# A change to a kernel

A Trainium2 kernel in raw Bass. Each change is traced through the code before it is run; then its result is given, and at the end why.

## The inputs

From the reference program:

~~~python
kernel_name = 'mk_decoder_preln_d1_seqx_r4_af5c03'
~~~

The reference program's inputs, by name, type and shape:

~~~text
x: float32 [8, 256, 512]
ctx_2048: float32 [8, 256, 512]
L0_attn_Wq: float32 [512, 512]
L0_attn_Wkv: float32 [512, 512]
L0_attn_Wo: float32 [512, 512]
L0_attn_bo: float32 [512]
L0_xattn_ssm_kernel: float32 [32, 512]
L0_xattn_D: float32 [32]
L0_ffn_gate_w: float32 [64, 512]
L0_ffn_e_bias: float32 [64]
L0_ffn_w1: float32 [64, 256, 512]
L0_ffn_w2: float32 [64, 512, 256]
L0_ffn_shared_up_w: float32 [1024, 512]
L0_ffn_shared_down_w: float32 [512, 1024]
~~~

## The kernel

This version passes the check below. Parts that the changes do not touch are left out, as marked.

~~~python
import numpy as np
from contextlib import ExitStack
import concourse.bass as bass
from concourse import mybir
P = 128
B, S, D = 8, 256, 512
T = B * S
NT = T // P
DC = D // P
H, KVH, HD = 16, 8, 32
NEG = -1e9
WIN, GLOB = 128, 64
# ... lines 13 to 15 left out
SH, SD = 32, 8
NPAIR = 36
E, K, NG, TKG, CAP, I = 64, 6, 8, 4, 128, 256
SHD = 1024
# ... lines 20 to 27 stand in the diff
        for name, bank in names:
            assert name not in self.at, name
# ... lines 30 to 32 left out
        self.after = [a + times * b for a, b in zip(before, per)]
    def bank(self, name):
        return self.at[name][0]
    def free(self, name, i=0):
        bank, n = self.at[name]
        return (self.before[bank] + n + 1) + i * self.per[bank]
    def drained(self, name, i=0):
        return self.free(name, i) + 1
    def all_drained(self, bank):
        return self.after[bank] + 1
    def filled(self, name, i=0):
        bank, n = self.at[name]
        return (self.before[bank] + n + 1) + i * self.per[bank]
def program(nc, a, out):
    f32, u32 = mybir.dt.float32, mybir.dt.uint32
    ALU, ACT, AX = mybir.AluOpType, mybir.ActivationFunctionType, mybir.AxisListType
    V, G, A, TE = nc.vector, nc.gpsimd, nc.scalar, nc.tensor
    ds = bass.ds
    toep = nc.dram_tensor("toeplitz_rows", (SH, P + D), f32, kind="Internal").ap()
    xrows = nc.dram_tensor("token_rows", (ROWS, XW), f32, kind="Internal").ap()
    ctx = ExitStack()
    with ctx:
        def sb(name, shape, dt=f32):
            return ctx.enter_context(nc.sbuf_tensor(name, shape, dt))
        def sem(name):
            return ctx.enter_context(nc.semaphore(name))
        X = sb("residual", [P, NT, D])
        QT2 = sb("features_T", [P, DC, T])
        x3T = QT2
        ident = sb("ident", [P, P])
        stats1 = sb("stats1", [P, 4, 6])
        meanvar1 = sb("meanvar1", [P, 4, 2])
        rstd1 = sb("rstd1", [P, 4])
        stats = sb("stats", [P, NT, 6])
        meanvar = sb("meanvar", [P, NT, 2])
        rstd = sb("rstd", [P, NT])
        minus_half = sb("minus_half", [P, NT])
# ... lines 70 to 77 left out
        tile_rows = sb("tile_rows", [P, 2])
# ... lines 79 to 82 left out
        def carve(shape, at=None, rows=P):
            n = int(np.prod(shape))
            if at is not None:
                place[0] = at
            v = arena[0:rows, place[0]:place[0] + n]
            place[0] += n
            assert place[0] <= AREA, place[0]
            if len(shape) > 1:
                names = "abcde"[:len(shape)]
                v = v.rearrange(f"p ({' '.join(names)}) -> p {' '.join(names)}",
                                **{c: s for c, s in zip(names, shape)})
            return v
# ... lines 95 to 97 left out
        bo = carve([D])
        rope = carve([2, 2, HD])
        bias = carve([KVH, QB, P])
        xln = carve([4, D])
        xl2 = xln
# ... lines 103 to 114 left out
        msum = carve([PAIRS, DC, 2])
        vmean = carve([2, 4, B])
# ... lines 117 to 122 stand in the diff
        oT = carve([4, 2 * QB * 64])
        mean_out = xln[:, 0, :]
        NTR = 4
        tring = carve([NTR, D], at=0)
        cring = carve([NTR, DC * B, 12])
        O2 = carve([DC, B, S])
        kvb = carve([NTR, DC * B, NPAIR], at=11904)
# ... lines 130 to 137 stand in the diff
        sdT = carve([SHD // P, D])
        gwT = carve([DC, E])
# ... lines 140 to 146 stand in the diff
        t3 = carve([NT, E])
        t4 = carve([NT, E])
# ... lines 149 to 156 left out
        key = carve([T // 2])
# ... lines 158 to 162 left out
        hid = carve([2, SHD // P, D], at=0)
        UE, NY = 8, 4
        GROUP = 2 * UE
# ... lines 166 to 177 left out
        ps = ctx.enter_context(nc.psum_tensor("ps", [P, NBANK, 512], f32))
        full = [sem(f"bank{k}_filled") for k in range(NBANK)]
        empt = [sem(f"bank{k}_drained") for k in range(NBANK)]
        w_loaded = sem("attention_weights_loaded")
        tables_loaded = sem("rope_bias_wo_loaded")
        tile_loaded = [sem(f"x_tile{u}_loaded") for u in range(4)]
        x_loaded = sem("x_loaded")
# ... lines 185 to 192 left out
        bo_added = sem("bo_added")
# ... lines 194 to 204 left out
        head_loaded = [sem(f"head_slot{k}_loaded") for k in range(NTR)]
        kv_ready = sem("kv_products_ready")
        qx_ready = sem("q_cyclic_ready")
        ffnw_loaded = sem("ffn_weights_loaded")
        conv_filled = [sem(f"head_slot{k}_multiplied") for k in range(NTR)]
# ... lines 210 to 216 stand in the diff
        x3_written = [sem(f"x3_slot{k}_written") for k in range(NX)]
        score_ready = sem("exp_logits_ready")
        sel_ready = sem("selection_ready")
# ... lines 220 to 236 left out
        upper_written = sem("upper_result_rows_begun")
# ... lines 238 to 282 left out
        for part in ("xT", "qk", "kqT"):
# ... lines 284 to 286 left out
        for i in range(PAIRS):
            names = []
            pair_fills(i)
# ... lines 290 to 298 stand in the diff
        for c in range(2):
            names += [(("up", c, j), j % 4) for j in range(SHD // P)]
            names += [(("dn", c, j), 4 + j) for j in range(4)]
        names += [(("idxT",), 0)]
        FS = Fills(FC.after, names)
# ... lines 304 to 314 stand in the diff
            load(wq, "wq", w_loaded)
            load(wkv, "wkv", w_loaded)
# ... lines 317 to 322 left out
            for s in (*empt, *conv_used, *conv_filled, *y_filled, *y_ready, hsq_ready):
                sp.sem_inc(s, 1)
            sp.sem_inc(scatter_landed, 5)
            sp.sem_inc(conv_done, 2)
# ... lines 327 to 335 stand in the diff
            sp.dma_start(xrows[T:ROWS, D:XW], zeros[:, 0:E]).then_inc(zero_written, 16)
            sp.wait_ge(pad_ready, 1)
            sp.dma_start(toep[:], kpad[:]).then_inc(toep_written, 16)
            sp.wait_ge(full[FA1.bank(("vmid",))], FA1.filled(("vmid",)))
            sp.wait_ge(toep_written, 16)
            toep_v = bass.AP(toep.tensor, 1, [[P + D, SH], [1, P], [1, D]])
            with sp.Fori(0, SH // NTR) as i:
                for s in range(NTR):
                    sp.wait_ge(conv_filled[s], i + 1)
                    sp.wait_ge(toep_written, 16)
                    sp.dma_start(tring[:, s:s + 1, :], toep_v[ds(i * NTR + s, 1), :, :].rearrange("h p d -> p h d"))\
# ... lines 347 to 359 stand in the diff
                if s == 6:
# ... lines 361 to 367 stand in the diff
                load_expert(s, 0)
            with sp.Fori(1, E // UE) as i:
                for s in range(UE):
                    sp.wait_ge(scatter_begun, i * UE + (s - AHEAD + 1))
                    load_expert(s, i)
            sp.wait_ge(added, 16 * (E + len(TILE_LINKS)))
        @block.gpsimd
        def _(pool):
            G.memset(ident[:], 0.0)
            G.memset(minus_half[:], -0.5)
# ... lines 378 to 384 stand in the diff
            def ln1_rstd(i):
                for k, u in enumerate((slice(0, 2), slice(2, 4)) if i == 0 else (slice(0, 4),)):
                    pool.wait_ge(stats_ready, i + 1 + (k if i == 0 else 1))
# ... lines 388 to 395 stand in the diff
                        pool.wait_ge(empt[F.bank((f, m))], F.drained((f, m), n))
                    G.tensor_tensor(roped[:, m, :], by_cos[:, m, :], by_sin[:, m, :], ALU.add).then_inc(rope_ready, 1)
# ... lines 398 to 427 left out
            def pair_products(s, i):
# ... lines 429 to 432 left out
                rows = kvb[:, s, :, :].rearrange("p m (u n) -> p m u n", u=4)
# ... lines 434 to 444 left out
            def half_sums(s, i):
                pool.wait_ge(conv_used[s], i + 2)
                pv = prodb[:, s % 2, 2 * B:, :, :].rearrange("p m j k -> p (m j) k")
                G.tensor_tensor(halfsum[:, s % 2].rearrange("p m j k -> p (m j) k"), pv[:, :, 0:4], pv[:, :, 4:8],
                                ALU.add).then_inc(half_ready, 1)
            pair_products(0, 0)
            pair_products(1, 0)
# ... lines 452 to 478 stand in the diff
                    pool.wait_ge(empt[FS.bank(("up", c, j))], FS.drained(("up", c, j)))
# ... lines 480 to 494 left out
            G.tensor_tensor(W, W, cnt.unsqueeze(2).broadcast_to((P, NT, E)), ALU.mult)
# ... lines 496 to 502 stand in the diff
            def gather(s):
# ... lines 504 to 523 left out
            last = E // GROUP - 1
# ... lines 525 to 529 left out
            def group(j, more):
                tiles = 0
# ... lines 532 to 546 left out
        def _(act):
            def load(dst, name, s):
                act.dma_start(dst, a[name]).then_inc(s, 16)
            def evacuate(fills, name, i, dst, src, scale=None):
                bank = fills.bank(name)
                act.wait_ge(full[bank], fills.filled(name, i))
                kw = {} if scale is None else {"scale": scale}
                A.activation(dst, src, ACT.Copy, **kw).then_inc(empt[bank], 1)
            def quad(bank, rows=P):
                return ps[0:rows, bank, :].rearrange("p (c t) -> p c t", c=4)
# ... lines 557 to 578 left out
            def tokens_T(F, n):
                for u in range(4):
                    name = ("xT", u)
                    src = quad(F.bank(name))
                    if u == 2:
                        act.wait_ge(full[F.bank(name)], F.filled(name, n))
                        A.activation(xlnT[:, :, 1, 64:P], src[:, :, 0:64], ACT.Copy)
                        A.activation(xlnT[:, :, 1, 0:64], src[:, :, 64:P], ACT.Copy).then_inc(empt[F.bank(name)], 1)
                    else:
                        evacuate(F, name, n, xlnT[:, :, {0: 0, 1: 2, 3: 3}[u], :], src)
# ... lines 589 to 634 left out
            act.wait_ge(empt[FQ.bank(name)], FQ.drained(name))
# ... lines 636 to 638 left out
            load(ebias, "ebias", ffnw_loaded)
# ... lines 640 to 668 stand in the diff
                    evacuate(FE, ("xgT", s), i, xgT[:, s % 2, :, :], quad(FE.bank(("xgT", s))))
# ... lines 670 to 682 left out
        def _(dve):
# ... lines 684 to 723 left out
            def value_means(F, n):
                bank = F.bank(("vmean",))
                dve.wait_ge(full[bank], F.filled(("vmean",), n))
                V.tensor_scalar(vmean, ps[:, bank, 0:2 * B].rearrange("p (c b) -> p c b", c=2).unsqueeze(2)
                                .broadcast_to((P, 2, 4, B)), 1.0 / S, None, ALU.mult).then_inc(empt[bank], 1)
            def first_rows(F, n, j):
                bank = F.bank(("first", j))
# ... lines 731 to 737 stand in the diff
                bank = F.bank(("first", j))
                dve.wait_ge(empt[bank], F.drained(("first", j), n))
# ... lines 740 to 746 stand in the diff
                    dve.wait_ge(bo_added, i + 1)
# ... lines 748 to 772 stand in the diff
                    V.drain()
                    V.tensor_scalar(rstd1[:, first:end], meanvar1[:, first:end, 1], EPS, None, ALU.add)\
                     .then_inc(stats_ready, 1)
            def ln1(i):
# ... lines 777 to 783 stand in the diff
                V.drain()
                V.tensor_reduce(asum, xln, axis=AX.X, op=ALU.add, apply_absolute_value=True).then_inc(asum_ready, 1)
# ... lines 786 to 829 left out
            def attention(F, n, i, more):
# ... lines 831 to 867 left out
                else:
# ... lines 869 to 889 left out
                    project(F, "end", 1, i)
# ... lines 891 to 897 stand in the diff
                for t in range(first, end):
                    V.bn_aggr(meanvar[:, t, :], stats[:, t, :])
                V.drain()
                V.tensor_scalar(rstd[:, first:end], meanvar[:, first:end, 1], EPS, None, ALU.add).then_inc(stats2_ready, 1)
# ... lines 902 to 926 left out
            def head_products(s, i):
# ... lines 928 to 944 left out
                V.tensor_tensor(view(pr, 18, (32, 2 * M), (8, 2), (1, 2)), view(y, 3, (32, 2 * M), (1, 2), (16, 2)),
                                view(q, 0, (4, 2 * M), (0, 2), (1, 2)), ALU.mult).then_inc(conv_used[s], 1)
            def head_sums(s, i):
                dve.wait_ge(conv_used[s], i + 2)
                o = O2.rearrange("p l b s -> p (l b) s")[:, :, ds((i * NTR + s) * SD, SD)]
# ... lines 950 to 1013 stand in the diff
            V.drain()
# ... lines 1015 to 1175 left out
        def _(pe):
            def fill(fills, name, i=0):
                bank = fills.bank(name)
                pe.wait_ge(empt[bank], fills.free(name, i))
                return bank
# ... lines 1181 to 1189 left out
            def product(out_ap, pairs):
                for n, (lhsT, rhs) in enumerate(pairs):
                    ins = TE.matmul(out_ap, lhsT, rhs, start=(n == 0), stop=(n == len(pairs) - 1))
                return ins
            def keep_clock(bank, count):
                for k in range(count):
                    TE.matmul(ps[:, bank, :], ident[:], zeros[:], start=True, stop=True)
# ... lines 1197 to 1341 left out
            qk_T_out(FA0, 0)
# ... lines 1343 to 1358 stand in the diff
                        pe.wait_ge(empt[k], FQ.all_drained(k))
# ... lines 1360 to 1362 left out
                for c in range(DC):
                    ins = TE.transpose(ps[:, bank, c * P:(c + 1) * P], xl2[:, t % 4, c * P:(c + 1) * P], ident[:])
# ... lines 1365 to 1419 stand in the diff
                bank = fill(FC, ("selT", q))
                for k in range(4):
                    ins = TE.transpose(ps[:, bank, k * P:(k + 1) * P],
                                       sel[:, 4 * q + k, :, :].rearrange("p h e -> p (h e)"), ident[:])
# ... lines 1424 to 1434 stand in the diff
                for c in range(DC):
                    ins = TE.transpose(ps[:, bank, c * P:(c + 1) * P], xg[:, s, c * P:(c + 1) * P], ident[:])
                ins.then_inc(full[bank], 1)
            def hidden(s, i):
                pe.wait_ge(empt[FE.bank(("xgT", s))], FE.drained(("xgT", s), i))
                pe.wait_ge(wexp_loaded[s], i * 16 + 16)
                bank = fill(FE, ("h", s), i)
                for j in range(2):
                    ins = product(ps[:, bank, j * P:(j + 1) * P],
                                  [(wring[s][:, c * I + j * P:c * I + (j + 1) * P], xgT[:, s % 2, c, :])
                                   for c in range(DC)])
                ins.then_inc(full[bank], 1)
            def outputs(s, i):
                pe.wait_ge(hsq_ready, i * UE + (s + 2))
                pe.wait_ge(y_ready[(s - 2) % NY], i * (UE // NY) + ((s - 2) // NY + 2))
# ... lines 1450 to 1462 stand in the diff
                    b, half = (r - 9) // 3, (r - 9) % 3
# ... lines 1464 to 1466 left out
                    for k in range(4 * half, 4 * half + 4):
                        ins = TE.matmul(ps[:, 7, :], htile[:, k, :].rearrange("p (m b) -> p b m", b=2)[:, b, :], sdT[:, k, :],
# ... lines 1469 to 1480 stand in the diff
            for k in (4, 5):
                pe.wait_ge(empt[k], FS.all_drained(k))
            def experts(j, count, end=False):
                for r in range(1, count + 1):
                    if r < GROUP - 2 or not end:
                        tokens_T((r + 2) % UE, j * 2 + (r + 2) // UE)
                    if r < GROUP - 1 or not end:
# ... lines 1488 to 1495 stand in the diff
            experts(E // GROUP - 1, GROUP - 1, True)
def constants():
    f = np.float32
    half = HD // 2
# ... lines 1500 to 1549 left out
~~~

## The check

Each version is built for the chip and then run in the instruction-level simulator with its race detector on. The run must end, and the outputs must be finite and agree with the reference within bounds. A version can fail by a data race, a semaphore race, a deadlock, NaN or inf, wrong values, a read of memory that it has not written, or a refusal by the build. The simulator fills memory that was never written with NaN and refuses most reads of bytes that still belong to an earlier tile.

## Change 1, to the kernel above

~~~diff
--- before.py
+++ after.py
@@ -20,8 +20,10 @@
 ROWS = T + P
 XW = D + E
 EPS = 1e-5
-TILES3 = list(range(1, NT, 2)) + list(range(0, NT, 2))
+ODD, EVEN = list(range(1, NT, 2)), list(range(0, NT, 2))
 NBANK = 8
+def home(t):
+    return t % 2 * (NT // 2) + t // 2
 class Fills:
     def __init__(self, before, names, times=1):
         self.before, self.at, per = list(before), {}, [0] * NBANK
@@ -117,6 +119,8 @@
         asum = carve([4])
         edec = carve([4])
         cgate = carve([3])
+        by_parity = X[:].rearrange("p (g k) d -> p g k d", g=2)
+        rows_by_parity = lambda v: v.rearrange("(k g p) d -> p g k d", g=2, p=P)
         spare = QT2[:].rearrange("p c t -> p (c t)")
         kT = spare[:, 0:4 * 192].rearrange("p (b c t) -> p b c t", b=2, c=2)
         by_sin = spare[:, 3072:3072 + 3 * QK].rearrange("p (m d) -> p m d", m=3)
@@ -130,8 +134,9 @@
         qx = carve([NTR, DC * B, SD])
         prodb = carve([2, DC * B, 8, 8])
         halfsum = carve([2, 2 * B, 8, 4])
+        x3 = carve([4, D])
+        oeven, x3e = x3[:, 0:2, :], x3[:, 2:4, :]
         assert place[0] <= 25088
-        oeven = carve([NT // 2, D], at=11904)
         NW, AHEAD = 8, 6
         wfixed = carve([4, 2048], at=16896)
         suT = carve([DC, SHD])
@@ -140,7 +145,6 @@
         ebias = carve([E])
         tri = carve([64])
         NX = 4
-        x3 = carve([NX, D], at=0)
         W = carve([NT, E], at=9216)
         t1 = carve([NT, E])
         t2 = carve([NT, E])
@@ -210,7 +214,11 @@
         conv_used = [sem(f"head_slot{k}_products_taken") for k in range(NTR)]
         half_ready = sem("head_half_sums_ready")
         conv_done = sem("heads_convolved")
+        aside_filled = sem("even_tiles_transposed")
+        aside_drained = sem("even_tiles_evacuated")
         even_added = sem("even_tiles_added")
+        x3e_ready = sem("even_x3_ready")
+        x3e_written = sem("even_x3_written")
         stats3_ready = sem("ln3_stats_ready")
         rstd3_ready = sem("ln3_rstd_ready")
         x3_ready = [sem(f"x3_slot{k}_ready") for k in range(NX)]
@@ -290,9 +298,9 @@
             FA.append(Fills(FA[-1].after if FA else FA0.after, names))
         FA1 = FA[-1]
         FQ = Fills(FA1.after, [(("x2T", t), 4 + t % 4) for t in range(NT)])
-        names = [(("o", t), 4 * (t % 2) + t // 2 % 4) for t in sorted(range(NT), key=lambda t: t % 2)]
-        names += [(("x3T", t), 4 + k % 4) for k, t in enumerate(TILES3)]
-        names += [(("logit", 0), 2), (("logit", 1), 3)]
+        names = [(("o", t), 4 + k % 4) for k, t in enumerate(ODD)]
+        names += [(("x3T", t), 4 + k % 4) for k, t in enumerate(ODD)]
+        names += [(("logit", 0), 3), (("logit", 1), 3)]
         names += [(("selT", q), 4 + q) for q in range(2)]
         FC = Fills(FQ.after, names)
         names = []
@@ -304,11 +312,17 @@
         FE = Fills(FS.after, [(("xgT", s), s % 2) for s in range(UE)] + [(("h", s), 2 + s % 2) for s in range(UE)]
                    + [(("tile_up", k), 6) for k in range(2)] + [(("tile_dn",), 7)],
                    E // UE)
+        HEAD_LOOPS = SH // NTR - 4
+        ASIDE = {19: ("o", 0), 20: ("o", 1), 21: ("o", 2), 22: ("o", 3),
+                 28: ("x", 0), 29: ("x", 1), 30: ("x", 2), 31: ("x", 3)}
+        aside_turn = {h: k for k, h in enumerate(sorted(ASIDE))}
+        def aside_banks(h):
+            return 4 * (h % 2) + 2, 4 * (h % 2) + 3
         block = ctx.enter_context(nc.Block())
         @block.sync
         def _(sp):
             for u in range(4):
-                sp.dma_start(X[:, u, :], a["x"][u * P:(u + 1) * P, :]).then_inc(tile_loaded[u], 16)
+                sp.dma_start(X[:, home(u), :], a["x"][u * P:(u + 1) * P, :]).then_inc(tile_loaded[u], 16)
             def load(dst, name, s):
                 sp.dma_start(dst, a[name]).then_inc(s, 16)
             sp.wait_ge(tile_loaded[1], 16)
@@ -327,9 +341,10 @@
             sp.wait_ge(tables_loaded, 16 * 4)
             for i in range(1, PAIRS):
                 if i > 1:
-                    sp.wait_ge(x_loaded, i * 16 - 16)
-                sp.dma_start(X[:, i * 4:i * 4 + 4, :],
-                             a["x"][i * (4 * P):(i + 1) * (4 * P), :].rearrange("(t p) d -> p t d", p=P)).then_inc(x_loaded, 16)
+                    sp.wait_ge(x_loaded, i * 32 - 32)
+                for g in range(2):
+                    sp.dma_start(by_parity[:, g, 2 * i:2 * i + 2, :],
+                                 rows_by_parity(a["x"])[:, g, 2 * i:2 * i + 2, :]).then_inc(x_loaded, 16)
             sp.wait_ge(consts_ready, 1)
             sp.dma_start(out[T:ROWS, :], zeros[:]).then_inc(zero_written, 16)
             sp.dma_start(xrows[T:ROWS, 0:D], zeros[:]).then_inc(zero_written, 16)
@@ -347,13 +362,15 @@
                       .then_inc(head_loaded[s], 16)
                     sp.dma_start(cring[:, s, :, :].rearrange("p m i -> p (m i)"),
                                  a["ctxE"][ds((i * NTR + s) * P, P), :]).then_inc(head_loaded[s], 16)
-            for k, t in enumerate(TILES3):
+            for k, t in enumerate(ODD):
                 sp.wait_ge(x3_ready[k % NX], k // NX + 1)
                 sp.dma_start(xrows[t * P:(t + 1) * P, 0:D], x3[:, k % NX, :]).then_inc(x3_written[k % NX], 16)
             sp.wait_ge(gates_ready, 1)
             sp.dma_start(xrows[0:T, D:XW].rearrange("(t p) c -> p t c", p=P), W).then_inc(gates_written, 16)
             def load_expert(s, i):
                 sp.dma_start(wring[s], a["wexp"][ds((i * UE + s) * P, P), :]).then_inc(wexp_loaded[s], 16)
+            for k in range(NX):
+                sp.wait_ge(x3_written[k], 16 * (NT // 2 // NX))
             for s in range(UE):
                 if s == 4:
                     sp.wait_ge(upper_written, 16)
@@ -361,7 +378,7 @@
                     for first, last in ((0, 3), (4, 6), (7, 7)):
                         name = ("dn", last // 4, last % 4)
                         sp.wait_ge(empt[FS.bank(name)], FS.drained(name))
-                        sp.dma_start(out[0:T, :].rearrange("(t p) d -> p t d", p=P)[:, first:last + 1, :],
+                        sp.dma_start(rows_by_parity(out[0:T, :])[:, 0, first:last + 1, :],
                                      X[:, first:last + 1, :]).then_inc(out_written, 16)
                 if s >= AHEAD:
                     sp.wait_ge(scatter_begun, s - AHEAD + 1)
@@ -378,7 +395,6 @@
             G.memset(minus_one[:], -1.0)
             G.memset(zeros[:], 0.0)
             G.memset(kpad[:, 0:P], 0.0)
-            G.iota(tile_rows[:], [[P, 2]], base=T // 8, channel_multiplier=1, allow_small_or_imprecise_dtypes=True)
             G.drain()
             G.affine_select(out=ident[:], in_=ident[:], compare_op=ALU.not_equal, fill=1.0, base=0,
                             pattern=[[-1, P]], channel_multiplier=1).then_inc(consts_ready, 1)
@@ -388,8 +404,9 @@
                     G.tensor_tensor(rstd1[:, u], rstd1[:, u], minus_half[:, u], ALU.pow).then_inc(rstd_ready, 1)
             def add_bias(i):
                 pool.wait_ge(xln_ready, i * 4 + 4)
-                G.tensor_tensor(X[:, ds(i * 4, 4), :], X[:, ds(i * 4, 4), :],
-                                bo.unsqueeze(1).broadcast_to((P, 4, D)), ALU.add).then_inc(bo_added, 1)
+                xt = by_parity[:, :, 2 * i:2 * i + 2, :]
+                G.tensor_tensor(xt, xt, bo.unsqueeze(1).unsqueeze(1).broadcast_to((P, 2, 2, D)), ALU.add)\
+                 .then_inc(bo_added, 1)
             def rotate(F, n):
                 for m in range(3):
                     for f in "kq":
@@ -452,27 +469,39 @@
             for k, tiles in enumerate((slice(0, NT - 4), slice(NT - 4, NT))):
                 pool.wait_ge(stats2_ready, k + 1)
                 G.tensor_tensor(rstd[:, tiles], rstd[:, tiles], minus_half[:, tiles], ALU.pow).then_inc(rstd2_ready, 1)
-            last = SH // NTR - 1
-            with pool.Fori(0, last) as i:
+            def add_even(h):
+                pool.wait_ge(aside_drained, aside_turn[h] + 1)
+                for k in range(2):
+                    at = home(2 * (2 * ASIDE[h][1] + k))
+                    ins = G.tensor_tensor(X[:, at, :], X[:, at, :], oeven[:, k, :], ALU.add)
+                ins.then_inc(even_added, 1)
+            def rstd3(parity, n, first=0, end=NT // 2):
+                pool.wait_ge(stats3_ready, n)
+                r = rstd[:].rearrange("p (k g) -> p g k", g=2)[:, parity, first:end]
+                G.tensor_tensor(r, r, minus_half[:, first:end], ALU.pow).then_inc(rstd3_ready, 1)
+            with pool.Fori(0, HEAD_LOOPS) as i:
                 for s in range(NTR):
                     pair_products((s + 2) % NTR, i + (s + 2) // NTR)
                     half_sums(s, i)
-            for s in range(NTR):
-                if s < NTR - 2:
-                    pair_products(s + 2, last)
-                half_sums(s, last)
-            for t in range(0, NT, 2):
-                pool.wait_ge(empt[FC.bank(("o", t))], FC.drained(("o", t)))
-                G.tensor_tensor(X[:, t, :], X[:, t, :], oeven[:, t // 2, :], ALU.add).then_inc(even_added, 1)
-            for half in range(2):
-                pool.wait_ge(stats3_ready, half + 1)
-                r = rstd[:].rearrange("p (k g) -> p g k", g=2)[:, 1 - half, :]
-                G.tensor_tensor(r, r, minus_half[:, 0:NT // 2], ALU.pow).then_inc(rstd3_ready, 1)
+            for h in range(HEAD_LOOPS * NTR, SH):
+                if h + 2 < SH:
+                    pair_products((h + 2) % NTR, (h + 2) // NTR)
+                half_sums(h % NTR, h // NTR)
+                if ASIDE.get(h + 1, " ")[0] == "o":
+                    add_even(h + 1)
+                if h == 24:
+                    rstd3(0, 1)
+            rstd3(1, 2, 0, NX)
+            rstd3(1, 3, NX, NT // 2)
             pool.wait_ge(sel_ready, 1)
             for h in range(2):
                 G.iota(rev[h * E:(h + 1) * E, :], [[-1, T // 2]], base=T - h * (T // 2), channel_multiplier=0,
                        allow_small_or_imprecise_dtypes=True)
             G.iota(slotno, [[1, P]], base=0, channel_multiplier=0, allow_small_or_imprecise_dtypes=True)
+            G.drain()
+            for k in range(4):
+                G.iota(tile_rows[32 * k:32 * k + 32, :], [[T // 8, 2]], base=32 + 64 * k, channel_multiplier=1,
+                       allow_small_or_imprecise_dtypes=True)
             G.drain().then_inc(rev_ready, 1)
             for c in range(2):
                 for j in range(SHD // P):
@@ -496,7 +525,8 @@
             G.drain()
             G.tensor_scalar(W, W, 2.5, None, ALU.mult).then_inc(gates_ready, 1)
             for k in range(NX):
-                pool.wait_ge(x3_written[k], 16 * (NT // NX))
+                pool.wait_ge(x3_written[k], 16 * (NT // 2 // NX))
+            pool.wait_ge(x3e_written, 16 * (NT // 2))
             pool.wait_ge(gates_written, 16)
             pool.wait_ge(zero_written, 16 * 3)
             pool.wait_ge(idx_ready, 1)
@@ -640,29 +670,60 @@
             load(tri, "tri", ffnw_loaded)
             A.drain()
             qv = QT2[:].rearrange("p l (b s) -> p (l b) s", b=B)
-            with act.Fori(0, SH // NTR) as i:
+            def queries(s, i):
+                h = i * NTR + s
+                act.wait_ge(conv_used[s], i + 1)
+                A.activation(qx[:, s, :, :], qv[:, :, ds(h * SD, SD)], ACT.Copy).then_inc(qx_ready, 1)
+            def evacuate_even(h):
+                what, n = ASIDE[h]
+                act.wait_ge(aside_filled, aside_turn[h] + 1)
+                if what == "o" and n:
+                    act.wait_ge(even_added, n)
+                for k, bank in enumerate(aside_banks(h)):
+                    t = 2 * (2 * n + k)
+                    if what == "o":
+                        ins = A.activation(oeven[:, k, :], ps[:, bank, :], ACT.Copy)
+                    else:
+                        ins = A.activation(x3T[:, :, t * P:(t + 1) * P], quad(bank), ACT.Copy)
+                ins.then_inc(aside_drained, 1)
+            def store_even(n):
+                act.wait_ge(x3e_ready, n + 1)
+                for k in range(2):
+                    t = 2 * (2 * n + k)
+                    act.dma_start(xrows[t * P:(t + 1) * P, 0:D], x3e[:, k, :]).then_inc(x3e_written, 16)
+            with act.Fori(0, HEAD_LOOPS) as i:
                 for s in range(NTR):
-                    h = i * NTR + s
-                    act.wait_ge(conv_used[s], i + 1)
-                    A.activation(qx[:, s, :, :], qv[:, :, ds(h * SD, SD)], ACT.Copy).then_inc(qx_ready, 1)
-            for t in range(0, NT, 2):
-                evacuate(FC, ("o", t), 0, oeven[:, t // 2, :], ps[:, FC.bank(("o", t)), :])
-            for t in TILES3:
+                    queries(s, i)
+            for h in range(HEAD_LOOPS * NTR, SH + 1):
+                if h < SH:
+                    queries(h % NTR, h // NTR)
+                if h - 1 in ASIDE:
+                    if ASIDE[h - 1][0] == "x":
+                        store_even(ASIDE[h - 1][1])
+                    evacuate_even(h - 1)
+            up_v = lambda c, j: hid[:, c, j, :]
+            def hidden_out(c, j):
+                bank = FS.bank(("up", c, j))
+                act.wait_ge(full[bank], FS.filled(("up", c, j)))
+                A.activation(up_v(c, j), ps[:, bank, :], ACT.Relu).then_inc(empt[bank], 1)
+            def logits_out(parity):
+                bank = FC.bank(("logit", parity))
+                act.wait_ge(full[bank], FC.filled(("logit", parity)))
+                A.activation(t1.rearrange("p (k g) e -> p g k e", g=2)[:, parity], ps[:, bank, :].rearrange("p (t e) -> p t e", e=E),
+                             ACT.Exp, scale=-1.0).then_inc(empt[bank], 1)
+            act.wait_ge(full[FC.bank(("o", ODD[-1]))], FC.filled(("o", ODD[-1])))
+            logits_out(0)
+            hidden_out(0, 0)
+            for k, t in enumerate(ODD):
                 name = ("x3T", t)
                 evacuate(FC, name, 0, x3T[:, :, t * P:(t + 1) * P], quad(FC.bank(name)))
-            for k in range(2):
-                act.wait_ge(full[2 + k], FC.filled(("logit", k)))
-                A.activation(t1[:, 8 * k:8 * k + 8, :], ps[:, 2 + k, :].rearrange("p (t e) -> p t e", e=E),
-                             ACT.Exp, scale=-1.0).then_inc(empt[2 + k], 1)
-            out_v = out[0:T, :].rearrange("(t p) d -> p t d", p=P)
-            act.dma_start(out_v[:, NT // 2:, :], X[:, NT // 2:, :]).then_inc(upper_written, 16)
-            for k in range(NX):
-                act.wait_ge(x3_written[k], 16 * (NT // NX))
+                if k == NX - 1:
+                    hidden_out(0, 1)
+            logits_out(1)
+            act.dma_start(rows_by_parity(out[0:T, :])[:, 1, :, :], by_parity[:, 1, :, :]).then_inc(upper_written, 16)
             for c in range(2):
-                for j in range(SHD // P):
-                    bank = FS.bank(("up", c, j))
-                    act.wait_ge(full[bank], FS.filled(("up", c, j)))
-                    A.activation(hid[:, c % 2, j, :], ps[:, bank, :], ACT.Relu).then_inc(empt[bank], 1)
+                for j in range(2 if c == 0 else 0, SHD // P):
+                    hidden_out(c, j)
             with act.Fori(0, E // GROUP) as j:
                 for r in range(GROUP):
                     s, i = r % UE, j * 2 + r // UE
@@ -731,7 +792,7 @@
                 dve.wait_ge(bo_added, j + 1)
                 dve.wait_ge(full[bank], F.filled(("first", j), n))
                 for b in range(2):
-                    xt = X[0:64, 4 * j + 2 * b, :]
+                    xt = X[0:64, home(4 * j + 2 * b), :]
                     ins = V.tensor_tensor(xt, xt, ps[64 * b:64 * b + 64, bank, :], ALU.add)
                 ins.then_inc(empt[bank], 1)
             def first_stats(F, n, j):
@@ -740,7 +801,7 @@
                 G, middle = (FA[j + 1], ("wo", "mid")) if j < PAIRS - 1 else (F, ("end", "mid"))
                 dve.wait_ge(empt[G.bank(middle)], G.drained(middle))
                 for b in range(2):
-                    V.bn_stats(stats[:, 4 * j + 2 * b, :], X[:, 4 * j + 2 * b, :])
+                    V.bn_stats(stats[:, 4 * j + 2 * b, :], X[:, home(4 * j + 2 * b), :])
             def project(F, key, part, i):
                 bank = F.bank((key, part))
                 if part == 0:
@@ -748,25 +809,25 @@
                 dve.wait_ge(full[bank], F.filled((key, part)))
                 if part == "mid":
                     for b in range(2):
-                        xt = X[64:P, ds(i * 4 + 2 * b, 1), :].rearrange("p t d -> p (t d)")
+                        xt = X[64:P, home(i * 4 + 2 * b), :]
                         ins = V.tensor_tensor(xt, xt, ps[64 * b:64 * b + 64, bank, :], ALU.add)
                     ins.then_inc(empt[bank], 1)
                 else:
-                    xt = X[:, ds(i * 4 + (2 * part + 1), 1), :].rearrange("p t d -> p (t d)")
+                    xt = X[:, home(i * 4 + (2 * part + 1)), :]
                     V.tensor_tensor(xt, xt, ps[:, bank, :], ALU.add).then_inc(empt[bank], 1)
             def ln2_stats(F, key, part, i):
                 bank = F.bank((key, part))
                 dve.wait_ge(empt[bank], F.drained((key, part)))
                 V.bn_stats(stats[:, ds(i * 4 + (2 * part + 1), 1), :].rearrange("p t d -> p (t d)"),
-                           X[:, ds(i * 4 + (2 * part + 1), 1), :].rearrange("p t d -> p (t d)"))
+                           X[:, home(i * 4 + (2 * part + 1)), :])
             def ln1_stats(i):
                 if i:
-                    dve.wait_ge(x_loaded, i * 16)
+                    dve.wait_ge(x_loaded, i * 32)
                 for first, end in ((0, 2), (2, 4)) if i == 0 else ((0, 4),):
                     for u in range(first, end):
                         if i == 0:
                             dve.wait_ge(tile_loaded[u], 16)
-                        V.bn_stats(stats1[:, u, :], X[:, ds(i * 4 + u, 1), :].rearrange("p t d -> p (t d)"))
+                        V.bn_stats(stats1[:, u, :], X[:, home(i * 4 + u), :])
                     V.drain()
                     for u in range(first, end):
                         V.bn_aggr(meanvar1[:, u, :], stats1[:, u, :])
@@ -777,7 +838,7 @@
                 for u in range(4):
                     if u % 2 == 0:
                         dve.wait_ge(rstd_ready, i + 2 if i else 1 + u // 2)
-                    V.tensor_scalar(xln[:, u, :], X[:, ds(i * 4 + u, 1), :].rearrange("p t d -> p (t d)"),
+                    V.tensor_scalar(xln[:, u, :], X[:, home(i * 4 + u), :],
                                     meanvar1[:, u, 0:1], rstd1[:, u:u + 1], ALU.subtract, ALU.mult)\
                      .then_inc(xln_ready, 1)
             def gate_sums():
@@ -891,7 +952,7 @@
                     ln2_stats(F, "end", 1, i)
                     ln2_variances(NT - 4, NT)
             def ln2(t):
-                V.tensor_scalar(xl2[:, t % 4, :], X[:, t, :], meanvar[:, t, 0:1], rstd[:, t:t + 1],
+                V.tensor_scalar(xl2[:, t % 4, :], X[:, home(t), :], meanvar[:, t, 0:1], rstd[:, t:t + 1],
                                 ALU.subtract, ALU.mult).then_inc(xl2_ready, 1)
             def ln2_variances(first, end):
                 V.drain()
@@ -950,64 +1011,82 @@
                 V.tensor_reduce(o[:, 0:2 * B, :], prodb[:, s % 2, 0:2 * B], axis=AX.X, op=ALU.add)
                 dve.wait_ge(half_ready, i * NTR + s + 1)
                 V.tensor_reduce(o[:, 2 * B:, :], halfsum[:, s % 2], axis=AX.X, op=ALU.add).then_inc(conv_done, 1)
+            def ln3_stats(t):
+                V.bn_stats(stats[:, t, :], X[:, home(t), :])
+            def ln3_variances(parity, first=0, end=NT // 2):
+                V.drain()
+                for t in (EVEN, ODD)[parity][first:end]:
+                    V.bn_aggr(meanvar[:, t, :], stats[:, t, :])
+                V.drain()
+                V.tensor_scalar(rstd[:].rearrange("p (k g) -> p g k", g=2)[:, parity, first:end],
+                                meanvar[:].rearrange("p (k g) s -> p g k s", g=2)[:, parity, first:end, 1], EPS, None,
+                                ALU.add).then_inc(stats3_ready, 1)
+            def ln3(dst, t):
+                return V.tensor_scalar(dst, X[:, home(t), :], meanvar[:, t, 0:1], rstd[:, t:t + 1],
+                                       ALU.subtract, ALU.mult)
+            def even_stats(n):
+                dve.wait_ge(even_added, n + 1)
+                for k in range(2):
+                    ln3_stats(2 * (2 * n + k))
+            def even_ln3(n):
+                if n == 0:
+                    dve.wait_ge(rstd3_ready, 1)
+                else:
+                    dve.wait_ge(aside_filled, 4 + n)
+                    dve.wait_ge(x3e_written, 32 * n)
+                for k in range(2):
+                    ins = ln3(x3e[:, k, :], 2 * (2 * n + k))
+                ins.then_inc(x3e_ready, 1)
             head_products(0, 0)
-            last = SH // NTR - 1
-            with dve.Fori(0, last) as i:
+            with dve.Fori(0, HEAD_LOOPS) as i:
                 for s in range(NTR):
                     head_products((s + 1) % NTR, i + (s + 1) // NTR)
                     head_sums(s, i)
-            for s in range(NTR):
-                if s < NTR - 1:
-                    head_products(s + 1, last)
-                head_sums(s, last)
-            V.drain()
-            def ln3_stats(t):
-                if t % 2:
-                    dve.wait_ge(empt[FC.bank(("o", t))], FC.drained(("o", t)))
-                else:
-                    dve.wait_ge(even_added, t // 2 + 1)
-                V.bn_stats(stats[:, t, :], X[:, t, :])
-            def ln3_variances(tiles):
-                V.drain()
-                for t in tiles:
-                    V.bn_aggr(meanvar[:, t, :], stats[:, t, :])
-                V.drain()
-                g = tiles[0]
-                V.tensor_scalar(rstd[:].rearrange("p (k g) -> p g k", g=2)[:, g, :],
-                                meanvar[:].rearrange("p (k g) s -> p g k s", g=2)[:, g, :, 1], EPS, None,
-                                ALU.add).then_inc(stats3_ready, 1)
-            odd, even = TILES3[:NT // 2], TILES3[NT // 2:]
-            for t in odd:
-                bank = FC.bank(("o", t))
-                dve.wait_ge(full[bank], FC.filled(("o", t)))
-                V.tensor_tensor(X[:, t, :], X[:, t, :], ps[:, bank, :], ALU.add).then_inc(empt[bank], 1)
-                if t > 1:
-                    ln3_stats(t - 2)
-            ln3_stats(odd[-1])
-            ln3_variances(odd)
-            for t in even[:3]:
-                ln3_stats(t)
-            for k, t in enumerate(TILES3):
-                if k == NX:
-                    for u in even[3:]:
-                        ln3_stats(u)
-                    ln3_variances(even)
-                if k % (NT // 2) == 0:
-                    dve.wait_ge(rstd3_ready, k // (NT // 2) + 1)
-                if k >= NX:
-                    before = ("x3T", TILES3[k - NX])
-                    dve.wait_ge(full[FC.bank(before)], FC.filled(before))
-                    dve.wait_ge(x3_written[k % NX], 16 * (k // NX))
-                V.tensor_scalar(x3[:, k % NX, :], X[:, t, :], meanvar[:, t, 0:1], rstd[:, t:t + 1],
-                                ALU.subtract, ALU.mult).then_inc(x3_ready[k % NX], 1)
+            for h in range(HEAD_LOOPS * NTR, SH):
+                if h + 1 < SH:
+                    head_products((h + 1) % NTR, (h + 1) // NTR)
+                head_sums(h % NTR, h // NTR)
+                if 19 <= h < 23:
+                    even_stats(h - 19)
+                if h == 23:
+                    ln3_variances(0)
+                if 24 <= h < 28:
+                    even_ln3(h - 24)
+            V.drain()
+            def odd_sums(first, end):
+                for k in range(first, end + 1):
+                    if k < end:
+                        t = ODD[k]
+                        bank = FC.bank(("o", t))
+                        dve.wait_ge(full[bank], FC.filled(("o", t)))
+                        V.tensor_tensor(X[:, home(t), :], X[:, home(t), :], ps[:, bank, :], ALU.add).then_inc(empt[bank], 1)
+                    if k > first:
+                        before = ODD[k - 1]
+                        dve.wait_ge(empt[FC.bank(("o", before))], FC.drained(("o", before)))
+                        ln3_stats(before)
+                ln3_variances(1, first, end)
+            def odd_ln3(first, end):
+                dve.wait_ge(rstd3_ready, 2 if first == 0 else 3)
+                for k in range(first, end):
+                    if k >= NX:
+                        before = ("x3T", ODD[k - NX])
+                        dve.wait_ge(full[FC.bank(before)], FC.filled(before))
+                        dve.wait_ge(x3_written[k % NX], 16 * (k // NX))
+                    ln3(x3[:, k % NX, :], ODD[k]).then_inc(x3_ready[k % NX], 1)
+            odd_sums(0, NX)
+            dve.wait_ge(aside_filled, 8)
+            dve.wait_ge(x3e_written, 16 * (NT // 2))
+            odd_ln3(0, NX)
+            odd_sums(NX, NT // 2)
+            odd_ln3(NX, NT // 2)
             dve.wait_ge(ffnw_loaded, 16 * 5)
             tile64 = (P, NT, E)
             V.memset(W, 1.0)
             V.drain()
             V.memset(W[:, :, 0:1], 0.0)
             for k in range(2):
-                half = t1[:, 8 * k:8 * k + 8, :]
-                dve.wait_ge(empt[2 + k], FC.drained(("logit", k)))
+                half = t1.rearrange("p (k g) e -> p g k e", g=2)[:, k]
+                dve.wait_ge(empt[FC.bank(("logit", k))], FC.drained(("logit", k)))
                 V.tensor_scalar(half, half, 1.0, None, ALU.add)
                 V.drain()
                 V.reciprocal(half, half)
@@ -1343,16 +1422,32 @@
             pe.wait_ge(tables_loaded, 16 * 4)
             for i in range(PAIRS):
                 attention(FA[i], 0, i, i < PAIRS - 1)
-            def convolve(s, i):
+            def bank_group_free(s, i):
+                pe.wait_ge(conv_used[(s + 2) % NTR], i + (s // 2 + 1))
+            def convolve(s, i, asides=0):
                 pe.wait_ge(head_loaded[s], i * 32 + 32)
                 pe.wait_ge(kv_ready, i * NTR + s + 1)
-                pe.wait_ge(conv_used[(s + 2) % NTR], i + (s // 2 + 1))
+                bank_group_free(s, i)
                 for lt in range(DC):
+                    if asides and lt == 2:
+                        pe.wait_ge(aside_drained, asides)
                     ins = product(ps[:, 4 * (s % 2) + lt, :].rearrange("p (u n) -> p u n", n=16)[:, :, 0:9],
                                   [(tring[:, s, (lt - mt) * P:(lt - mt + 1) * P],
                                     kvb[:, s, mt * B:(mt + 1) * B, :].rearrange("p b n -> p (b n)"))
                                    for mt in range(lt + 1)])
                 ins.then_inc(conv_filled[s], 1)
+            def transpose_even(h):
+                what, n = ASIDE[h]
+                bank_group_free(h % NTR, h // NTR)
+                if what == "o":
+                    pe.wait_ge(conv_done, SH // 2 + 2)
+                else:
+                    pe.wait_ge(x3e_ready, n + 1)
+                for k, bank in enumerate(aside_banks(h)):
+                    for c in range(DC):
+                        src = O2[:, c, 2 * n + k, 0:P] if what == "o" else x3e[:, k, c * P:(c + 1) * P]
+                        ins = TE.transpose(ps[:, bank, c * P:(c + 1) * P], src, ident[:])
+                ins.then_inc(aside_filled, 1)
             for t in range(NT):
                 if t == 2:
                     for k in range(4):
@@ -1365,55 +1460,62 @@
                 ins.then_inc(full[bank], 1)
             for k in range(4, NBANK):
                 pe.wait_ge(empt[k], FQ.all_drained(k))
-            with pe.Fori(0, SH // NTR - 1) as i:
+            with pe.Fori(0, HEAD_LOOPS) as i:
                 for s in range(NTR):
                     convolve((s + 1) % NTR, i + (s + 1) // NTR)
-            for s in range(1, NTR):
-                convolve(s, SH // NTR - 1)
-            pe.wait_ge(conv_done, SH // 2 + 2)
-            pe.wait_ge(conv_used[NTR - 2], SH // NTR + 1)
-            for k, t in enumerate(sorted(range(NT), key=lambda t: t % 2)):
-                bank = fill(FC, ("o", t))
-                if k == NT // 2:
-                    pe.wait_ge(conv_used[NTR - 1], SH // NTR + 1)
-                    keep_clock(bank, 2)
-                    pe.wait_ge(conv_done, SH + 2)
-                at = (t % 2) * P
-                for c in range(DC):
-                    ins = TE.transpose(ps[:, bank, c * P:(c + 1) * P], O2[:, c, t // 2, at:at + P], ident[:])
-                ins.then_inc(full[bank], 1)
+            for h in range(HEAD_LOOPS * NTR + 1, SH):
+                if h in ASIDE:
+                    transpose_even(h)
+                convolve(h % NTR, h // NTR, aside_turn[h] + 1 if h in ASIDE else 0)
             def logits(t):
-                name = ("x3T", t)
-                pe.wait_ge(empt[FC.bank(name)], FC.drained(name))
-                bank = fill(FC, ("logit", t // 8))
-                ins = product(ps[:, bank, (t % 8) * E:(t % 8 + 1) * E],
+                if t in ODD:
+                    name = ("x3T", t)
+                    pe.wait_ge(empt[FC.bank(name)], FC.drained(name))
+                bank = fill(FC, ("logit", t % 2))
+                ins = product(ps[:, bank, (t // 2) * E:(t // 2 + 1) * E],
                               [(x3T[:, c, t * P:(t + 1) * P], gwT[:, c, :]) for c in range(DC)])
-                if t in (NT // 2 - 2, NT - 2):
+                if t >= NT - 2:
                     ins.then_inc(full[bank], 1)
-            pe.wait_ge(ffnw_loaded, 16 * 5)
-            for k, t in enumerate(TILES3):
-                bank = fill(FC, ("x3T", t))
-                if k == 0:
-                    keep_clock(bank, 8)
-                pe.wait_ge(x3_ready[k % NX], k // NX + 1)
-                for c in range(DC):
-                    ins = TE.transpose(ps[:, bank, c * P:(c + 1) * P], x3[:, k % NX, c * P:(c + 1) * P], ident[:])
-                ins.then_inc(full[bank], 1)
-                if k:
-                    logits(TILES3[k - 1])
-            logits(TILES3[-1])
             def shared_up(c, js):
+                tiles = [x3T[:, k, :].rearrange("p (a h t) -> p a h t", h=2, t=P)[:, 4 * c:4 * c + 4, 0, :] for k in range(DC)]
                 for j in js:
                     bank = fill(FS, ("up", c, j))
-                    product(ps[:, bank, :], [(suT[:, k, j * P:(j + 1) * P], x3T[:, k, c * 512:(c + 1) * 512])
-                                             for k in range(DC)]).then_inc(full[bank], 1)
+                    product(ps[:, bank, :].rearrange("p (a t) -> p a t", t=P),
+                            [(suT[:, k, j * P:(j + 1) * P], tiles[k]) for k in range(DC)]).then_inc(full[bank], 1)
             def shared_down(c, js):
                 pe.wait_ge(hid_ready, (c + 1) * (SHD // P))
                 for j in js:
                     bank = fill(FS, ("dn", c, j))
                     product(ps[:, bank, :], [(hid[:, c % 2, k, j * P:(j + 1) * P], sdT[:, k, :])
                                              for k in range(SHD // P)]).then_inc(full[bank], 1)
-            shared_up(0, range(SHD // P))
+            def transpose_odd(first, end):
+                for k in range(first, end):
+                    t = ODD[k]
+                    bank = fill(FC, ("x3T", t))
+                    pe.wait_ge(x3_ready[k % NX], k // NX + 1)
+                    for c in range(DC):
+                        ins = TE.transpose(ps[:, bank, c * P:(c + 1) * P], x3[:, k % NX, c * P:(c + 1) * P], ident[:])
+                    ins.then_inc(full[bank], 1)
+                    if k > first:
+                        logits(ODD[k - 1])
+                logits(ODD[end - 1])
+            pe.wait_ge(ffnw_loaded, 16 * 5)
+            pe.wait_ge(conv_used[NTR - 2], SH // NTR + 1)
+            for k, t in enumerate(EVEN):
+                if k % 2 == 0:
+                    pe.wait_ge(aside_drained, 5 + k // 2)
+                logits(t)
+            pe.wait_ge(conv_done, SH + 2)
+            for t in ODD:
+                bank = fill(FC, ("o", t))
+                for c in range(DC):
+                    ins = TE.transpose(ps[:, bank, c * P:(c + 1) * P], O2[:, c, t // 2, P:2 * P], ident[:])
+                ins.then_inc(full[bank], 1)
+            shared_up(0, range(1))
+            transpose_odd(0, NX)
+            shared_up(0, range(1, 2))
+            transpose_odd(NX, NT // 2)
+            shared_up(0, range(2, SHD // P))
             shared_up(1, range(3))
             pe.wait_ge(sel_ready, 1)
             for q in range(2):
@@ -1424,11 +1526,10 @@
                 ins.then_inc(full[bank], 1)
             shared_up(1, range(3, SHD // P))
             shared_down(0, range(4))
-            shared_down(1, range(2))
+            shared_down(1, range(3))
             pe.wait_ge(idxf_ready, 1)
             bank = fill(FS, ("idxT",))
             TE.transpose(ps[:, bank, 0:E], idxf, ident[0:E, 0:E]).then_inc(full[bank], 1)
-            shared_down(1, range(2, 3))
             def tokens_T(s, i):
                 pe.wait_ge(xg_loaded[s], i * 16 + 16)
                 bank = fill(FE, ("xgT", s), i)
@@ -1450,13 +1551,13 @@
                 product(ps[:, 4 + s % 2, :], [(hsq[:, s % 2, j, :], wring[s][:, DC * I + j * D:DC * I + (j + 1) * D])
                                               for j in range(2)]).then_inc(y_filled[s], 1)
             def tile_part(r, j):
-                rows = [x3T[:, c, T // 2:T].rearrange("p (g m a) -> p g a m", m=2 * P, a=2)[:, ds(j >> 1, 1), ds(j & 1, 1), :]
-                        .rearrange("p g a m -> p (g a m)") for c in range(DC)]
+                rows = [x3T[:, c, :].rearrange("p (g k h m a) -> p g h a k m", g=2, k=4, h=2, a=2)
+                        [:, ds(j >> 1, 1), 1, ds(j & 1, 1), :, :].rearrange("p g a k m -> p (g a k) m") for c in range(DC)]
                 if r in (1, 3, 5, 7):
                     q = r // 2
                     bank = fill(FE, ("tile_up", q % 2), j * 2 + q // 2)
                     for u in range(2):
-                        ins = product(ps[:, bank, u * 2 * P:(u + 1) * 2 * P],
+                        ins = product(ps[:, bank, u * 2 * P:(u + 1) * 2 * P].rearrange("p (k m) -> p k m", k=4),
                                       [(suT[:, c, (2 * q + u) * P:(2 * q + u + 1) * P], rows[c]) for c in range(DC)])
                     ins.then_inc(full[bank], 1)
                 if r in (9, 10, 12, 13):
@@ -1469,12 +1570,11 @@
                                         start=(k == 0), stop=(k == 7))
                     if half:
                         ins.then_inc(full[7], 1)
-            tokens_T(0, 0)
-            tokens_T(1, 0)
             bank = fill(FS, ("dn", 1, 3))
             for k in range(SHD // P):
-                if k == SHD // P // 2:
-                    hidden(0, 0)
+                if k == SHD // P - 3:
+                    tokens_T(0, 0)
+                    tokens_T(1, 0)
                 ins = TE.matmul(ps[:, bank, :], hid[:, 1, k, 3 * P:4 * P], sdT[:, k, :], start=(k == 0),
                                 stop=(k == SHD // P - 1))
             ins.then_inc(full[bank], 1)
@@ -1488,8 +1588,9 @@
                         hidden((r + 1) % UE, j * 2 + (r + 1) // UE)
                     outputs(r % UE, j * 2 + r // UE)
                     tile_part(r, j)
+            hidden(0, 0)
+            tokens_T(2, 0)
             outputs(0, 0)
-            tokens_T(2, 0)
             hidden(1, 0)
             with pe.Fori(0, E // GROUP - 1) as j:
                 experts(j, GROUP)
~~~

### Trace

1. Inventory in diff order.
- Host names: `ODD`, `EVEN`, `home(t)`. X slots 0..7 now hold even tiles and 8..15 odd tiles.
- Arena: `x3` moves from 0 to just after `halfsum`, and `oeven`, `x3e` are its halves.
- Semaphores: aside_filled, aside_drained, x3e_ready, x3e_written.
- Fills: "o" and "x3T" for odd tiles only on banks 4..7, and both logits on bank 3.
- `ASIDE`: work at heads 19..22 and 28..31, banks 2,3 or 6,7.
- SP: x load in two DMAs per pair, output by parity, x3 waits before expert loads.
- Pool: `add_bias` view, `add_even`, `rstd3`, late `tile_rows`.
- ACT: queries, even evacuations and stores, reordered hidden and logits.
- DVE: home indices, `even_stats`, `even_ln3`, `odd_sums`, `odd_ln3`.
- PE: `transpose_even`, logits order, shared_up views, tile_part view, expert prologue order.

2. Space. kvb 11904+4608=16512; qx +1024=17536; prodb +4096=21632; halfsum +1024=22656; x3 +2048=24704. The assert allows 25088, so it holds. `wfixed` at 16896 runs to 25088 and covers x3. Can an expert load overwrite x3 while it is still read? SP waits `x3_written[k] >= 32`, which covers the DMA reads. PE reads are covered by the earlier `gates_ready`, since the gates need all logits and those follow all x3T transposes.

3. t1 (10240..11264) and hid (0..8192) overlap O2 (3584..11776). ACT writes t1 in `logits_out(0)` only after `full` for ("o",15), the last O2 read. W at 9216 is set by DVE after it took every "o". Both are ordered.

4. x3T is QT2, which `queries` still reads. An even tile t=2b covers columns b*256+0..127; queries for head h read b*256+8h..8h+7. The first "x" evacuation runs on ACT after queries(29), and heads 16..31 touch only s>=128. Disjoint. Odd tiles are written after all queries. O2 likewise: even transposes need heads 0..15, and conv_done starts at 2, so `SH // 2 + 2` = 18 is exactly those.

5. Loops. HEAD_LOOPS=4. PE convolves 1..16 in the loop, then 17..31. DVE products 1..16 then 17..31, sums 0..15 then 16..31. Pool products reach 17, then 18..31. No head is skipped.

6. Bank freedom. Head 19: `conv_used[1] >= 4+2` = 6, meaning heads 1,5,9,13,17 plus the initial 1. Head 17 was the user of banks 4..7, so 6,7 are free. convolve(19) waits aside_drained 1 at lt=2. Head 30: conv_used[0]>=9, head 28 used. Correct.

7. Could the "o" asides deadlock? Pool at h=18 issues pair_products(20) and half_sums(18), then waits aside_drained 1. PE needs heads 17 used and 15 summed. ACT reaches the evacuation after queries(20), needing head 16 used. DVE at h=19 waits even_added 1, supplied by that. For aside 20: head 18 used, convolve(19) needs drained 1, ACT needs even_added 1. All are behind, none ahead. oeven reuse is guarded by `even_added >= n`.

8. The "x" asides are tighter. DVE at h=25 has issued products(26), then waits aside_filled 5 and x3e_written 32. PE must finish convolve(27): head 25 used, kv from Pool h=25, which runs before half_sums(25). Then transpose_even(28): conv_used[2]>=8, i.e. head 26 used. ACT: queries(29) needs head 25 used, then the store. At h=26: filled 6 needs head 27 used and convolve(28), whose kv comes from Pool h=26. At h=27: filled 7 needs head 28 used, just issued; x3e_written 96 comes from ACT at h=31, which needs head 27 used. transpose_even(31) needs head 29, DVE h=28. No cycle.

9. x3e_written is shared by DMAs. Two per turn, and waits are only at full multiples of 32, with the next turn's stores gated by x3e_ready, which follows that wait. The Trainium skill's DMA page warns of partial counts from shared semaphores; that case does not arise. x_loaded: 32 per pair, waits i*32-32 and i*32. Same conclusion.

10. Statistics. rstd3_ready: even 1 at Pool h=24 from stats3_ready 1 at DVE h=23; odd halves 2 and 3. DVE uses 2 for first=0, else 3. bn_stats to bn_aggr to variance are separated by `V.drain()`. Pool's even additions are waited through even_added.

11. Tail. "o" k=4..7 fill after DVE drains k=0..3. x3T k=0..3 need "o" 4..7 drained, which `odd_sums(NX, 8)` does without needing PE x3T. odd_ln3(0,NX) overwrites x3e after aside_filled 8 and x3e_written 128. odd_ln3(4,8) waits x3T full and x3_written 16. ACT: o15 full, logits 0, hidden(0,0), four evacuations, hidden(0,1), four more, logits 1. PE issues up(0,0), four transposes with logits, up(0,1), four more. These match; logit 1 needs logit 0 drained, which comes earlier on ACT.

12. Bank 3: even logits wait conv_used[2]>=9, head 30 used, and aside 30 was drained before convolve(30) lt=2. Each tile writes eight-way disjoint 64-column ranges, each product complete, so `first_mm` clearing only bits does no harm. up(0,3) needs logit 1 drained, and ACT drains it before hidden_out(0,2).

13. Values. shared_up selects (a,h=0): even tiles 4c..4c+3, added into X slots 4c+j, output through parity 0. tile_part: column i=64k+m; b=i%2 and partition 32k+m//2 give token 1024g+256k+128+4m2+2b+a. tile_rows[32k+m2,g]=32+64k+256g+m2; times 4 this is the same. Shapes [P,4,64] agree. The iota starts 0,32,64,96 are legal, and the values are right if channels count from the slice start; its reader is left out, so whether it waits rev_ready cannot be seen.

14. Expert prologue. tokens_T(2) now precedes outputs(0), and dn(1,2) precedes idxf_ready. The steady loop also runs tokens r+2 before outputs r. dn(1,2) needs DVE to drain dn(0,2) before idxf; that DVE code is left out. tokens_T(0) and (1) sit inside the open bank 7 group but write banks 0 and 1.

15. Views: add_bias is [P,2,2,512] on both sides, and Pool touches only SBUF. The "o", x3T and aside transposes write fp32 into whole banks.

16. Nothing printed fails. The residual risks are the unseen reader of tile_rows, unseen uses of X by plain tile index, and the moved dn(1,2). The riskiest new access is the x3T write into QT2 during queries, closed by the s<128 split. The forecast is a pass.

Verdict before the run: it passes the check (chance of passing: 79 in 100).

### Result

The version passed the check.

## Why change 1 passed

A near version failed with a data race:

~~~text
RaceCondition: Serialization hazard (Pool instruction with Q7 core 2 writing SBUF partitions 32-47 then Pool instruction with Q7 core 0 writing SBUF partitions 32-47): the earlier instruction is Pool instruction #290 and engine Pool is only synchronized with Pool instructions through #289 when the current instruction issues; two Q7 cores both reading, or both writing, the same 16 SBUF partitions at the same time can corrupt data and hang the Pool engine (seen on trn2 hardware). Make the Pool engine wait for the earlier instruction's completion before it issues the current one.
Earlier instruction:
[cut]
~~~

From that version to this one:

~~~diff
--- before.py
+++ after.py
@@ -498,8 +498,9 @@
                 G.iota(rev[h * E:(h + 1) * E, :], [[-1, T // 2]], base=T - h * (T // 2), channel_multiplier=0,
                        allow_small_or_imprecise_dtypes=True)
+            G.iota(slotno, [[1, P]], base=0, channel_multiplier=0, allow_small_or_imprecise_dtypes=True)
+            G.drain()
             for k in range(4):
                 G.iota(tile_rows[32 * k:32 * k + 32, :], [[T // 8, 2]], base=32 + 64 * k, channel_multiplier=1,
                        allow_small_or_imprecise_dtypes=True)
-            G.iota(slotno, [[1, P]], base=0, channel_multiplier=0, allow_small_or_imprecise_dtypes=True)
             G.drain().then_inc(rev_ready, 1)
             for c in range(2):
~~~

The change moves the fill of `tile_rows` out of the prologue. It becomes four Pool iotas that start at partitions 0, 32, 64 and 96, right after iotas with other starts. Q7 cores are counted from an operand's start partition. So `rev[0:64]` puts core 2 on partitions 32 to 47, while `tile_rows[32:64]` puts core 0 there.

The message of the near version names core 2, then core 0, on partitions 32-47. The likely pair is the first `rev` iota and the `tile_rows` iota with k = 1. The message states the rule: two cores must not both write the same 16 partitions at once. The GPSIMD page adds that consecutive Pool instructions are no barrier between cores.

In the passing version a `G.drain()` stands after `slotno` and before the loop. The four iotas then use cores 0 and 1 on disjoint blocks of 32, so they need nothing between them. The two `rev` iotas are disjoint as well. `G.drain().then_inc(rev_ready, 1)` follows the loop.

The old single iota filled `tile_rows[:]` from partition 0 in the prologue, followed by a drain, so the hazard was absent there.

The other tight places hold by printed waits: the x3e stores by `x3e_written`, the bank reuse by `bank_group_free` and `aside_drained`.

On a chip. No chip run of this version is shown, and a pass in the simulator leaves that open.

The trace in hindsight. The pass was reached mainly by steps 6 to 12, on bank reuse, the aside deadlock chain and the tail order, and their counts hold. The most fragile place was only brushed: step 13 checked the start partitions and values of the four iotas but not which Q7 cores write them, and never cited the added `G.drain()`. Step 16 named the x3T write as the riskiest access instead. Steps 13 and 14 rested on left-out lines (the reader of `tile_rows`, the DVE drain of dn(0,2)), and step 16 left unseen uses of X open. The pass settles these in the simulator only.

To carry over. When Pool instructions with different start partitions are placed next to each other, map each one's Q7 cores from its own start partition, and look for a drain or wait wherever two different cores touch the same 16 partitions.
